# A change to a kernel

A Trainium2 kernel in raw Bass. Each change is traced through the code before it is run; then its result is given, and at the end why.

## The inputs

The reference program's inputs, by name, type and shape:

~~~text
L0_attn_a_X: float32 [8, 512, 128]
L0_attn_a_w_qkv: float32 [128, 3072]
L0_attn_a_w_kvkv: float32 [128, 4096]
L0_attn_a_w_out: float32 [1024, 128]
L0_attn_a_b_out: float32 [128]
L0_attn_b_Wq: float32 [6, 128, 128]
L0_attn_b_bq: float32 [6, 128]
L0_attn_b_Wk: float32 [6, 128, 128]
L0_attn_b_bk: float32 [6, 128]
L0_attn_b_Wv: float32 [6, 128, 128]
L0_attn_b_bv: float32 [6, 128]
L0_attn_b_Wo: float32 [6, 128, 128]
L0_attn_b_bo: float32 [6, 128]
L0_attn_b_omega: float32 [6, 8, 8]
L0_attn_b_g1: float32 [6, 128]
L0_attn_b_be1: float32 [6, 128]
L0_attn_b_W1: float32 [6, 128, 512]
L0_attn_b_bf1: float32 [6, 512]
L0_attn_b_W2: float32 [6, 512, 128]
L0_attn_b_bf2: float32 [6, 128]
L0_attn_b_g2: float32 [6, 128]
L0_attn_b_be2: float32 [6, 128]
L0_ffn_gate_w: float32 [16, 128]
L0_ffn_expert_bias: float32 [16]
L0_ffn_w_gate: float32 [16, 128, 128]
L0_ffn_w_up: float32 [16, 128, 128]
L0_ffn_w_down: float32 [16, 128, 128]
L0_ffn_shared_gate_w: float32 [128, 128]
L0_ffn_shared_up_w: float32 [128, 128]
L0_ffn_shared_down_w: float32 [128, 128]
~~~

## The kernel

This version passes the check below. Parts that the changes do not touch are left out, as marked.

~~~python
from contextlib import ExitStack
import concourse.bass as bass
import concourse.mybir as mybir
import numpy as np
F32 = mybir.dt.float32
BF16 = mybir.dt.bfloat16
F32R = mybir.dt.float32r
ALU = mybir.AluOpType
ACT = mybir.ActivationFunctionType
AX = mybir.AxisListType
P = 128
TILES = 4
SEQ = TILES * P
LN_EPS = 1e-5
STAGES = ("a", "ffn", "b", "ffn")
def norm_block(nc, mem, groups, attention, tag, loads=None):
    with ExitStack() as ctx:
        def sb(name, shape, dt=F32):
            return ctx.enter_context(nc.sbuf_tensor(tag + name, shape, dt))
        def sem(name):
            return ctx.enter_context(nc.semaphore(tag + name))
        N = groups * TILES
# ... lines 23 to 27 left out
        if attention:
            xn = [sb(f"xn{i}", [P, TILES, P]) for i in range(2)]
            ps_t = [ctx.enter_context(nc.psum_tensor(tag + f"ps_t{i}", [P, 512], F32)) for i in range(2)]
# ... lines 31 to 33 left out
        def tile(ap, g, c):
            return ap[:, (g * TILES + c) * P:(g * TILES + c + 1) * P]
# ... lines 36 to 38 left out
                def _(sp):
                    x_in, tables, rest = loads
                    for g in range(groups):
                        sp.dma_start(*x_in(g)).then_inc(x_loaded[g], 16)
                    for dst, src in tables:
                        sp.dma_start(dst, src).then_inc(tables_loaded, 16)
                    for dst, src in rest:
                        sp.dma_start(dst, src).then_inc(mem["rest_loaded"], 16)
                    sp.wait_ge(tables_loaded, 16 * len(tables))
# ... lines 48 to 99 left out
                def _(pe):
                    pe.wait_ge(tables_loaded, 16 * len(loads[1]))
                    for g in range(groups):
                        pe.wait_ge(xn_done, (g + 1) * TILES)
                        if g >= 2:
                            pe.wait_ge(xT_done, g - 1)
                        for c in range(TILES):
                            t = nc.tensor.transpose(ps_t[g % 2][:, c * P:(c + 1) * P], xn[g % 2][:, c, :], mem["ident"][:])
                        t.then_inc(turned, 1)
                @block.scalar
                def _(act):
                    for g in range(groups):
                        act.wait_ge(turned, g + 1)
                        nc.scalar.copy(mem["xT"][:, g * SEQ:(g + 1) * SEQ], ps_t[g % 2][:]).then_inc(xT_done, 1)
def fills(plan, steps, bank):
    return sum(plan.FILLS[step].split().count(bank) for step in steps)
class Slot:
    def __init__(self, plan, steps, passed, slots, group, layer, parity, new_weights=False, build=None, final=False):
        self.plan = plan
        self.steps = steps
        self.passed, self.slots = passed, slots
        self.group = group
        self.layer = layer
        self.new_weights = new_weights
        self.build, self.final = build, final
        self.shift = 0 if steps is plan.LEAD else 1
        self.parity = parity
        self.parity_in = (parity + self.shift) % 2
    def of(self, phase):
        return self.group + {"in": self.shift, "mix": 0, "out": -1}[phase]
    def fill(self, bank, step):
        plan = self.plan
        n = sum(fills(plan, p, bank) for p in self.passed) + fills(plan, self.steps[:self.steps.index(step)], bank)
        return self.slots * fills(plan, plan.SLOT, bank) + n
def pipeline(e, plan, weights_in, weights_out, body, order=None):
    def run(slot, sequence):
        for step in slot.steps if order is None else [step for step in order if plan.joins(step, slot.steps)]:
            if step != "weights":
                body(step, slot, sequence)
            elif slot.build is not None:
                weights_in(slot.build, slot)
    B, once = plan.B, [plan.LEAD, plan.FIRST]
    weights_in(0, None)
    run(Slot(plan, plan.LEAD, [], 0, 0, 0, 0, new_weights=True), {"in": 0, "next": 1})
    run(Slot(plan, plan.FIRST, once[:1], 0, 0, 0, 0), {"in": 1, "next": 2})
    def layer(l, final):
        g = l * B
        def slot(z, parity, **more):
            return Slot(plan, plan.SLOT, once, g + (z - 1), g + z, l, parity, **more)
        weights_out(l, slot(1, 1, final=final))
        for z in range(1, B - 2):
            run(slot(z, z % 2), {"in": z + 1, "next": z + 2, "out": z - 1})
        run(slot(B - 2, 0, build=None if final else l + 1), {"in": B - 1, "next": B, "out": B - 3})
        if final:
            run(Slot(plan, plan.TAIL, once, g + (B - 2), g + (B - 1), l, 1), {"out": B - 2})
            run(Slot(plan, plan.END, once + [plan.TAIL], g + (B - 2), g + B, l, 0), {"out": B - 1})
        else:
            run(slot(B - 1, 1, new_weights=True), {"in": 0, "next": 1, "out": B - 2})
            run(slot(B, 0), {"in": 1, "next": 2, "out": B - 1})
    for l in range(plan.LAYERS):
        layer(l, l == plan.LAYERS - 1)
def sequence_of(tokens, z):
    return tokens[:, z * SEQ:(z + 1) * SEQ] if isinstance(z, int) else tokens[:, bass.ds(z * SEQ, SEQ)]
class AttentionPlan:
    SLOT = ("P0 T3 S0 W3 P1 inv P2 S1 L0 outs T0 P3 weights T1 L1 Xn S2 St W0 W1 Yi Ys T2 S3 W2 inc").split()
    LEAD = "X P0 P1 P2 L0 P3 L1 Xn St Yi Ys inc".split()
    ACT = "P0 T3 S0 P1 inv P2 S1 T0 P3 T1 S2 Ys T2 S3".split()
    DVE = "W3 S0 inv S1 L0 outs P3 weights L1 S2 St Ys S3 inc rot scale".split()
    FILLS = dict(X="", Xn="", Yi="", P0="a0 a1", P1="a2 a0", P2="a1 a2", L0="a0 a1", P3="a0 a1", St="a2", L1="a0 a1",
                 Ys="a0 a1", inc="a2", inv="t0", outs="a2", T0="t0", weights="", T1="t1", T2="t0 t1", T3="t0 t1",
                 **{f"S{c}": "s0 s1" for c in range(TILES)},
                 **{f"W{c}": "z" if c == TILES - 1 else "" for c in range(TILES)})
    BANKS = ["a0", "a1", "a2", "s0", "s1", "t0", "t1", "z"]
    WITH = dict(rot="Ys", scale="inc")
    END = "T3 W3 inv outs".split()
    FIRST = [step for step in SLOT if step not in ("T3", "W3", "inv", "outs")]
    TAIL = [step for step in SLOT if step[0] in "STWio" and step not in ("St", "inc")]
    def joins(self, step, steps):
        return self.WITH.get(step, step) in steps
def attention_block(nc, mem, ins, B):
    H, HD, EPS = 16, 64, 1e-8
    PAIRS = H // 2
    U = 2 * TILES
    D_MAJOR = dict(q=0, k=1, kk=2, vk=4)
    TOKEN_MAJOR = slice(2 * P, 5 * P)
    plan = AttentionPlan()
    plan.B, plan.LAYERS = B, PAIRS
    with ExitStack() as ctx:
        def sb(name, shape, dt=F32):
            return ctx.enter_context(nc.sbuf_tensor("a_" + name, shape, dt))
        def sem(name):
            return ctx.enter_context(nc.semaphore("a_" + name))
        staged = sb("staged", [P, 6 * P])
        w_hi, w_lo = sb("w_hi", [P, 5 * P], F32R), sb("w_lo", [P, 5 * P], F32R)
        w_o = sb("w_o", [P, P])
        x_hi, x_lo = sb("x_hi", [P, SEQ], F32R), sb("x_lo", [P, SEQ], F32R)
        qv = sb("qv", [P, TILES, 2, P])
        kkT = sb("kkT", [P, SEQ])
        k_own, k_swap = sb("k_own", [P, SEQ]), sb("k_swap", [P, SEQ])
        k_cos, k_sin = sb("k_cos", [P, SEQ]), sb("k_sin", [P, SEQ])
        y_own, y_swap = sb("y_own", [P, SEQ]), sb("y_swap", [P, SEQ])
        y_cos, y_sin = sb("y_cos", [P, SEQ]), sb("y_sin", [P, SEQ])
        state = sb("state", [P, TILES, HD])
        lin = [sb(f"lin{h}", [P, TILES, 2, P]) for h in range(2)]
        zk, zk_upto = sb("zk", [P, SEQ]), sb("zk_upto", [P, SEQ])
        norm2 = sb("norm2", [P, U])
        norm = sb("norm", [P, U])
        norm8 = sb("norm8", [P, U])
        tok = [sb(f"tok{i}", [P, TILES, 3 * P]) for i in range(2)]
        keys = [sb(f"keys{i}", [P, SEQ]) for i in range(2)]
# ... lines 210 to 220 left out
        ps = {k: ctx.enter_context(nc.psum_tensor("a_" + k, [P, 512], F32)) for k in ("a2", "t0", "t1", "z")}
        ps_a = ctx.enter_context(nc.psum_tensor("a_a", [P, 2, 512], F32))
        ps_s = ctx.enter_context(nc.psum_tensor("a_s", [P, 2, 512], F32))
# ... lines 224 to 226 left out
        filled = {k: sem("filled_" + k) for k in plan.BANKS}
        emptied = {k: sem("emptied_" + k) for k in plan.BANKS}
        EVENTS = dict(xcopy=2, k_swapped=32, k_cosd=1, k_sind=1, keys=1, y_swapped=32, y_parts=2, query=1, zk=1, zk_sums=1,
                      statec=2, pows=1, n8=1, scales=1, negs=4, shifts=4, inv=1, wide=1)
        PHASE = {n: "mix" if n in ("negs", "shifts") else "out" if n in ("inv", "wide") else "in" for n in EVENTS}
        s = {n: sem(n) for n in EVENTS}
        w_loaded, state_set = sem("w_loaded"), sem("state_set")
        made_in, made_out, w_built, wrapped = sem("made_in"), sem("made_out"), sem("w_built"), sem("wrapped")
        def begin(e, names):
            for n in names.split():
                e.sem_inc(s[n], 1)
        def wait(e, name, slot, n):
            e.wait_ge(s[name], slot.of(PHASE[name]) * EVENTS[name] + (n + 1))
        def wait_filled(e, bank, slot, step):
            e.wait_ge(filled[bank], slot.fill(bank, step) + 2)
        def wait_emptied(e, bank, slot, step):
            e.wait_ge(emptied[bank], slot.fill(bank, step) + 2)
        def wait_free(e, bank, slot, step):
            e.wait_ge(emptied[bank], slot.fill(bank, step) + 1)
        def wait_staged(e, hp, slot, step=None):
            e.wait_ge(w_loaded, (hp + 1) * 16)
            if slot is not None:
                for bank in ("a0", "a1", "a2"):
                    e.wait_ge(filled[bank], slot.fill(bank, step or slot.steps[0]) + 1)
            e.nop(nofuse=True)
        def rows(h):
            return slice(h * HD, (h + 1) * HD)
        with nc.Block() as block:
            @block.sync
            def _(sp):
                for n in ("k_swapped", "y_swapped"):
                    sp.sem_inc(s[n], 1)
                def load(hp):
                    sp.dma_start(staged[:], ins["pairs"][bass.ds(hp, 1), :, :].squeeze(0)).then_inc(w_loaded, 16)
                def weights_in(hp, slot):
                    if slot is None:
                        load(hp)
                def weights_out(hp, slot):
                    if not slot.final:
                        sp.wait_ge(made_in, hp + 2)
                        sp.wait_ge(made_out, hp + 2)
                        load(hp + 1)
                def swap(dst, src, done):
                    sp.dma_start(dst[0:P:2, :], src[1:P:2, :]).then_inc(done, 16)
                    sp.dma_start(dst[1:P:2, :], src[0:P:2, :]).then_inc(done, 16)
                def body(step, slot, sequence):
                    if step == "P3":
                        wait_emptied(sp, "a0", slot, "P3")
                        swap(k_swap, k_own, s["k_swapped"])
                    elif step == "Ys":
                        wait_emptied(sp, "a0", slot, "Ys")
                        swap(y_swap, y_own, s["y_swapped"])
                pipeline(sp, plan, weights_in, weights_out, body)
# ... lines 280 to 284 left out
            def _(pool):
# ... lines 286 to 289 left out
                def weights_in(hp, slot):
                    pass
                def weights_out(hp, slot):
                    pass
                def body(step, slot, sequence):
                    if step in ("X", "Xn"):
                        ahead = 2 * (step == "Xn")
                        if ahead:
                            wait_filled(pool, "a1", slot, "P3")
                            pool.nop(nofuse=True)
                        x_ = sequence_of(mem["xT"], sequence["in" if step == "X" else "next"])
# ... lines 301 to 303 left out
                        nc.gpsimd.tensor_tensor(x_lo[:], x_, x_hi[:].bitcast(F32), ALU.subtract).then_inc(s["xcopy"], 1)
                    elif step == "W3":
                        wait(pool, "inv", slot, 1)
                        pool.nop(nofuse=True)
                        nc.gpsimd.tensor_copy(inv_wide[:], inv_sum[:].unsqueeze(2).broadcast_to([P, U, HD])
                                              ).then_inc(s["wide"], 1)
                    elif step == "P3":
                        wait(pool, "k_swapped", slot, 32)
                        pool.nop(nofuse=True)
# ... lines 313 to 316 left out
                        nc.gpsimd.tensor_tensor(keys[slot.parity_in][:], k_cos[:], k_sin[:], ALU.add).then_inc(s["keys"], 1)
                    elif step == "inc":
                        wait_emptied(pool, "a2", slot, "inc")
                        pool.nop(nofuse=True)
                        nc.gpsimd.tensor_tensor(norm[:], norm2[:], mem["plus_half"][:, 0:U],
# ... lines 322 to 324 left out
            def _(pe):
                for k in plan.BANKS:
                    pe.sem_inc(filled[k], 1)
                def weights_in(hp, slot):
                    pass
                def weights_out(hp, slot):
                    pass
                def body(step, slot, sequence):
                    def free(bank):
                        wait_free(pe, bank, slot, step)
                    def ready(bank, of):
                        wait_emptied(pe, bank, slot, of)
                    def project(bank, operands, n=512):
                        free(bank)
                        for k, (w, x) in enumerate(((w_hi, x_hi), (w_hi, x_lo), (w_lo, x_hi))):
                            stationary, moving = operands(w, x)
                            t = nc.tensor.matmul(ps[bank][:, 0:n], stationary, moving, start=k == 0, stop=k == 2)
                        t.then_inc(filled[bank], 1)
                    def project_rows(bank, name):
                        at = D_MAJOR[name] * P
                        project(bank, lambda w, x: (w[:, at:at + P], x[:]))
                    def project_tokens(bank, c):
                        project(bank, lambda w, x: (x[:, c * P:(c + 1) * P], w[:, TOKEN_MAJOR]), 3 * P)
                    tokens = tok[slot.parity_in]
                    if step == "P0":
                        if slot.new_weights:
                            pe.wait_ge(made_in, slot.layer + (2 + slot.shift))
# ... lines 352 to 356 left out
                        project_rows("a1", "vk")
                    elif step == "P1":
                        project_tokens("a2", 0)
                        project_tokens("a0", 1)
                    elif step == "P2":
                        project_tokens("a1", 2)
                        project_tokens("a2", 3)
                    elif step == "P3":
                        project_rows("a0", "k")
                        project_rows("a1", "kk")
                    elif step in ("L0", "L1"):
                        half = int(step[1])
                        if half == 0:
                            ready("a0", "P0")
                            ready("a1", "P0")
                        for h in range(2):
                            free(f"a{h}")
                        for c in (2 * half, 2 * half + 1):
                            for h in range(2):
# ... lines 376 to 379 left out
                                if c % 2:
                                    t.then_inc(filled[f"a{h}"], 1)
                    elif step == "St":
                        ready("a2", "P1")
                        ready("a0", "P1")
                        ready("a1", "P2")
                        ready("a2", "P2")
                        free("a2")
                        for c in range(TILES - 1):
# ... lines 389 to 392 left out
                        t.then_inc(filled["a2"], 1)
                    elif step == "Yi":
                        for half in ("L0", "L1"):
                            for h in range(2):
                                ready(f"a{h}", half)
                        for c in range(TILES):
                            for h in range(2):
                                nc.tensor.matmul(yz[rows(h), c, :, :], tokens[:, c, h * HD:(h + 1) * HD],
                                                 lin[h][:, c, :, :], start=c % 2 == 0, stop=False, skip_group_check=True)
                    elif step == "Ys":
                        ready("a2", "St")
                        pe.nop(nofuse=True)
                        for c in range(TILES):
# ... lines 406 to 408 left out
                            if c % 2:
                                t.then_inc(filled[f"a{c // 2}"], 1)
                    elif step == "inc":
                        wait(pe, "zk_sums", slot, 1)
                        free("a2")
# ... lines 414 to 416 left out
                        t.then_inc(filled["a2"], 1)
                    elif step == "inv":
                        pe.wait_ge(s["wide"], slot.of("out") + 2)
                        free("t0")
# ... lines 421 to 424 left out
                        t.then_inc(filled["t0"], 1)
                    elif step == "outs":
                        pe.wait_ge(emptied["z"], slot.fill("z", "inv") + 1)
                        pe.wait_ge(made_out, slot.layer + 2)
                        free("a2")
# ... lines 430 to 452 left out
                    elif step[0] == "T":
                        c = int(step[1])
                        n = c + 1
                        banks = plan.FILLS[step].split()
                        for h in range(2):
                            bank, at = banks[h % len(banks)], (h * n if len(banks) == 1 else 0)
                            wait_emptied(pe, f"s{h}", slot, f"S{c}") if c < TILES - 1 else wait_free(pe, f"s{h}", slot, "T3")
                            if at == 0:
                                free(bank)
                            for j in range(n):
                                t = nc.tensor.transpose(ps[bank][:, (at + j) * P:(at + j + 1) * P],
                                                        prob[c % 2][h][:, j * P:(j + 1) * P], mem["ident"][:])
                            if len(banks) == 2 or h == 1:
                                t.then_inc(filled[bank], 1)
                    elif step[0] == "W":
                        c = int(step[1])
                        for bank in plan.FILLS[f"T{c}"].split():
                            ready(bank, f"T{c}")
                        if c == 0:
                            free("z")
                        values = tok[slot.parity if c < TILES - 1 else 1 - slot.parity]
                        for j in range(c + 1):
                            for h in range(2):
                                t = nc.tensor.matmul(ps["z"][rows(h), c * P:(c + 1) * P],
                                                     values[:, j, P + h * HD:P + (h + 1) * HD],
                                                     probT[c % 2][:, h, j * P:(j + 1) * P],
                                                     start=c == 0 and j == 0, stop=c == TILES - 1 and j == c,
                                                     skip_group_check=True)
                        if c == TILES - 1:
                            t.then_inc(filled["z"], 1)
                pipeline(pe, plan, weights_in, weights_out, body)
            @block.scalar
            def _(act):
                for k in plan.BANKS:
                    act.sem_inc(emptied[k], 1)
                act.sem_inc(made_out, 1)
                def weights_in(hp, slot):
                    pass
                def weights_out(hp, slot):
                    wait_staged(act, hp, slot)
                    nc.scalar.copy(w_o[:], staged[:, 5 * P:6 * P]).then_inc(made_out, 1)
                    act.wait_ge(made_out, hp + 2)
                    act.nop(nofuse=True)
                def body(step, slot, sequence):
                    def full(bank):
                        wait_filled(act, bank, slot, step)
                    if step == "P0":
                        for n in range(2):
                            full(f"a{n}")
                            nc.scalar.copy(qv[:, :, n, :], ps[f"a{n}"].rearrange("p (c n) -> p c n", c=TILES)
                                           ).then_inc(emptied[f"a{n}"], 1)
                    elif step in ("P1", "P2"):
                        for n, bank in enumerate(plan.FILLS[step].split()):
                            full(bank)
                            nc.scalar.copy(tok[slot.parity_in][:, 2 * (step == "P2") + n, :],
                                           ps[bank][:, 0:3 * P]).then_inc(emptied[bank], 1)
                    elif step == "P3":
                        for dst, bank in ((k_own, "a0"), (kkT, "a1")):
                            full(bank)
                            nc.scalar.copy(dst[:], ps[bank]).then_inc(emptied[bank], 1)
                    elif step == "Ys":
                        full("a0")
                        full("a1")
                        nc.scalar.copy(y_own[:].rearrange("p (c n) -> p c n", c=TILES), yz[:, :, 0, :]
                                       ).then_inc(emptied["a0"], 1)
                    elif step == "inv":
                        full("t0")
                        nc.scalar.copy(inv_rows[:], ps["t0"][:]).then_inc(emptied["t0"], 1)
                    elif step[0] == "T":
                        c = int(step[1])
                        n, banks = (c + 1) * P, plan.FILLS[step].split()
                        for i, bank in enumerate(banks):
                            hs = slice(0, 2) if len(banks) == 1 else slice(i, i + 1)
                            full(bank)
                            nc.scalar.copy(probT[c % 2][:, hs, 0:n],
                                           ps[bank][:, 0:2 * n // len(banks)].rearrange("p (h n) -> p h n", n=n)
                                           ).then_inc(emptied[bank], 1)
                    elif step[0] == "S":
                        c = int(step[1])
                        wait(act, "shifts", slot, c + 1)
                        if c == 0:
                            act.wait_ge(s["inv"], slot.of("mix") + 1)
                            act.nop(nofuse=True)
                        for h in range(2):
                            k = 2 * c + h
                            nc.scalar.activation(prob[c % 2][h][:, 0:(c + 1) * P], ps[f"s{h}"][:, 0:(c + 1) * P],
                                                 ACT.Exp, bias=shift[:, k:k + 1], scale=scale[slot.parity][:, k:k + 1],
                                                 accum_out=row_sum[:, k:k + 1]).then_inc(emptied[f"s{h}"], 1)
                pipeline(act, plan, weights_in, weights_out, body, plan.ACT)
            @block.vector
            def _(dve):
                dve.sem_inc(made_in, 1)
                begin(dve, "k_cosd y_parts query zk zk_sums statec n8 scales negs shifts inv")
                nc.vector.tensor_copy(state[:, 0, :], mem["state0"][:]).then_inc(state_set, 1)
                dve.wait_ge(state_set, 1)
                def weights_in(hp, slot):
                    wait_staged(dve, hp, slot, "weights")
                    nc.vector.tensor_copy(w_hi[:], staged[:, 0:5 * P]).then_inc(w_built, 1)
                    dve.wait_ge(w_built, hp + 1)
                    nc.vector.tensor_tensor(w_lo[:], staged[:, 0:5 * P], w_hi[:].bitcast(F32),
                                            ALU.subtract).then_inc(made_in, 1)
                def weights_out(hp, slot):
                    pass
                def body(step, slot, sequence):
                    def full(bank):
                        wait_filled(dve, bank, slot, step)
                    if step == "P3":
                        wait_emptied(dve, "a0", slot, "P3")
                        nc.vector.tensor_tensor(k_cos[:], k_own[:], mem["cos2"][:], ALU.mult).then_inc(s["k_cosd"], 1)
                    elif step in ("L0", "L1"):
                        half = int(step[1])
                        for h in range(2):
                            full(f"a{h}")
                            nc.vector.tensor_tensor(
# ... lines 567 to 569 left out
                                ALU.mult).then_inc(emptied[f"a{h}"], 1)
                    elif step == "St":
                        full("a2")
                        for c in range(TILES - 1):
# ... lines 574 to 577 left out
                            t.then_inc(s["statec"] if c < TILES - 2 else emptied["a2"], 1)
                    elif step == "Ys":
                        wait_emptied(dve, "a1", slot, "P3")
                        wait_emptied(dve, "a0", slot, "Ys")
                        nc.vector.tensor_tensor(zk[:].rearrange("p (c n) -> p c n", c=TILES), yz[:, :, 1, :],
                                                kkT[:].rearrange("p (c n) -> p c n", c=TILES),
                                                ALU.mult).then_inc(emptied["a1"], 1)
                        wait_emptied(dve, "a1", slot, "Ys")
                        nc.vector.tensor_tensor_scan(zk_upto[:], mem["ones"][:], zk[:], 0.0, ALU.mult,
                                                     ALU.add).then_inc(s["zk_sums"], 1)
                    elif step == "inc":
                        full("a2")
                        nc.vector.tensor_scalar(norm2[:], ps["a2"][:, 0:U], float(HD * HD), 0.0,
                                                ALU.add, ALU.max).then_inc(emptied["a2"], 1)
                    elif step == "rot":
                        wait_emptied(dve, "a0", slot, "Ys")
                        nc.vector.tensor_tensor(y_cos[:], y_own[:], mem["cos2"][:], ALU.mult).then_inc(s["y_parts"], 1)
                        wait(dve, "y_swapped", slot, 32)
# ... lines 596 to 606 left out
                    elif step[0] == "S":
# ... lines 608 to 614 left out
                        nc.vector.tensor_tensor(shift[:, two], neg_max[:, two], scale[slot.parity][:, two],
                                                ALU.mult).then_inc(s["shifts"], 1)
                    elif step == "W3":
                        for h in range(2):
                            wait_free(dve, f"s{h}", slot, "T3")
                        nc.vector.reciprocal(inv_sum[:], row_sum[:]).then_inc(s["inv"], 1)
                    elif step == "inv":
                        wait_emptied(dve, "t0", slot, "inv")
                        dve.wait_ge(filled["z"], slot.fill("z", "inv") + 1)
                        nc.vector.tensor_tensor(headsT[:], ps["z"][:], inv_rows[:], ALU.mult).then_inc(emptied["z"], 1)
                    elif step == "outs":
                        full("a2")
                        x4 = sequence_of(mem["x"], sequence["out"])
                        nc.vector.tensor_tensor(x4, ps["a2"][:], x4, ALU.add).then_inc(emptied["a2"], 1)
                pipeline(dve, plan, weights_in, weights_out, body, plan.DVE)
class TransformerPlan:
    SLOT = ("turn att project values Wo mapq A1 mapk h1 keys weights F1 sums S0 F2 nums A0 S1").split()
    LEAD = "turn project values mapq mapk keys sums S0 A0 S1".split()
    FIRST = "turn project values mapq A1 mapk keys weights sums S0 nums A0 S1".split()
    TAIL = "att Wo A1 h1 F1 F2 nums".split()
    END = "att Wo h1 F1 F2".split()
    DVE = "values Wo Wo_norm mapk keys weights F1 sums S0 F2 nums F2_norm S1".split()
    WITH = dict(Wo_norm="Wo", F2_norm="F2")
    FILLS = dict(weights="", turn="w0", project="w1 w0", values="n1", mapq="s0 s1", mapk="s2 s3", keys="w0 w1", sums="w0 w1",
                 S0="s0 s1 s2 s3", S1="s0 s1 s2 s3", A0="n0", A1="n1",
                 nums="w0 n1", att="n0", Wo="n0", h1="n0", F1="s0 s1 s2 s3", F2="w1")
    def joins(self, step, steps):
        return self.WITH.get(step, step) in steps
    BANKS = ["w0", "w1", "s0", "s1", "s2", "s3", "n0", "n1"]
def transformer_block(nc, mem, ins, B):
    L, H, D, FEAT, FT = 6, 16, 8, 16, 4
    V = D + 1
    EPS = 1e-6 * FEAT
    HALF = H // 2 * V
    SPAN, SPANS = P // 2, 2 * TILES
    PAD = 16
    ROOT = float(D) ** -0.25
    plan = TransformerPlan()
    plan.B, plan.LAYERS = B, L
    with ExitStack() as ctx:
        def sb(name, shape, dt=F32):
            return ctx.enter_context(nc.sbuf_tensor("t_" + name, shape, dt))
        def sem(name):
            return ctx.enter_context(nc.semaphore("t_" + name))
# ... lines 659 to 685 left out
        den = sb("den", [P, 2, TILES, 8])
        inv = sb("inv", [P, 2, TILES, 8])
        att = sb("att", [P, TILES, P])
        attT = sb("attT", [P, SEQ])
# ... lines 690 to 696 left out
        ps = {k: ctx.enter_context(nc.psum_tensor("t_" + k, [P, 512], F32)) for k in plan.BANKS}
        filled = {k: sem("filled_" + k) for k in plan.BANKS}
        emptied = {k: sem("emptied_" + k) for k in plan.BANKS}
        EVENTS = dict(o_now=1, o_bias=1, kz=4, kv_sum=3, v_tok=1, v_pad=1, den=2, inv=2,
                      stats=8, mv=8, eps=2, rstd=2, xn=8, scaled=2, h1b=1, o_new=1)
        PHASE = {n: "in" if n in ("o_now", "kz", "kv_sum", "v_tok", "v_pad") else "mix" if n in ("den", "inv") else "out"
# ... lines 703 to 708 left out
        LOADS = 6
        with nc.Block() as block:
            @block.sync
            def _(sp):
                with sp.Fori(0, L) as l:
                    for made in list(made_in.values()) + list(made_out.values()):
                        sp.wait_ge(made, l + 1)
                    for dst, name in ((next_sq, "t_sq"), (next_1, "t_w1"), (next_2, "t_w2"),
                                      (next_omega, "t_omega"), (next_cols, "t_cols")):
                        sp.dma_start(dst[:], ins[name][bass.ds(l, 1), :, :].squeeze(0)).then_inc(w_loaded, 16)
                    sp.dma_start(next_rows[:], ins["t_rows"][bass.ds(l, 1), :].squeeze(0)
                                 .partition_broadcast(P)).then_inc(w_loaded, 16)
                sp.wait_ge(w_loaded, L * 16 * LOADS)
            def begin(e, names):
                for n in names.split():
                    e.sem_inc(s[n], B + 1 if n == "o_new" else 1)
            def wait_staged(e, l, slot, step=None):
                e.wait_ge(w_loaded, (l + 1) * (16 * LOADS))
                if slot is not None:
                    for bank in ("w0", "w1", "s2", "s3"):
                        e.wait_ge(filled[bank], slot.fill(bank, step or slot.steps[0]) + 1)
                e.nop(nofuse=True)
            def wait(e, name, slot, n):
                e.wait_ge(s[name], slot.of(PHASE[name]) * EVENTS[name] + (n + 1 + (B if name == "o_new" else 0)))
            def wait_filled(e, bank, slot, step, n=0):
                e.wait_ge(filled[bank], slot.fill(bank, step) + (n + 2))
            def wait_emptied(e, bank, slot, step, n=0):
                e.wait_ge(emptied[bank], slot.fill(bank, step) + (n + 2))
            def wait_free(e, bank, slot, step, n=0):
                e.wait_ge(emptied[bank], slot.fill(bank, step) + (n + 1))
            def chunk(c):
                return slice(c * P, (c + 1) * P)
# ... lines 741 to 743 left out
                def weights_in(l, slot):
                    pass
                def weights_out(l, slot):
                    wait_staged(pool, l, slot)
                    pool.wait_ge(s["o_new"], l * B + (B + 1))
                    pool.nop(nofuse=True)
                    nc.gpsimd.tensor_copy(rows[:].rearrange("p a n -> p (a n)"), next_rows[:, P:7 * P])
                    nc.gpsimd.tensor_tensor(be1_bf2[:], next_rows[:, 3 * P:4 * P], next_rows[:, 4 * P:5 * P],
                                            ALU.add).then_inc(made_out["pool"], 1)
                    pool.wait_ge(made_out["pool"], l + 2)
                    pool.nop(nofuse=True)
                def row(n):
                    return rows[:, n, :].unsqueeze(1).broadcast_to([P, TILES, P])
# ... lines 757 to 778 left out
            def _(pe):
                for k in plan.BANKS:
                    pe.sem_inc(filled[k], 1)
                def weights_in(l, slot):
                    pass
                def weights_out(l, slot):
                    pass
                def strip(r):
                    return slice(32 * r, 32 * (r + 1))
                def scores(slot, t, parity):
                    for r in range(4):
                        wait_free(pe, f"s{r}", slot, f"S{t}")
                    pe.nop(nofuse=True)
                    for u in range(SPANS):
                        for r in range(4):
                            mm = nc.tensor.matmul(ps[f"s{r}"][:, u * SPAN:(u + 1) * SPAN],
                                                  kz[t][strip(r), u, :, :].rearrange("p h n -> p (h n)"),
                                                  phi_q[parity][t][strip(r), u * SPAN:(u + 1) * SPAN], start=True, stop=True)
                            if u == SPANS - 1:
                                mm.then_inc(filled[f"s{r}"], 1)
# ... lines 799 to 820 left out
                def body(step, slot, sequence):
                    def free(bank, n=0):
                        wait_free(pe, bank, slot, step, n)
                    def ready(bank, of, n=0):
                        wait_emptied(pe, bank, slot, of, n)
# ... lines 826 to 862 left out
                    elif step == "sums":
                        wait(pe, "v_tok", slot, 1)
                        for t_, bank in enumerate(("w0", "w1")):
# ... lines 866 to 874 left out
                            t.then_inc(filled[bank], 1)
                    elif step == "S0":
                        wait(pe, "kz", slot, 2)
                        for bank in ("s0", "s1"):
                            ready(bank, "mapq")
                        scores(slot, 0, slot.parity_in)
                    elif step == "S1":
                        wait(pe, "kz", slot, 4)
                        scores(slot, 1, slot.parity_in)
# ... lines 884 to 935 left out
            def _(act):
                for k in plan.BANKS:
                    act.sem_inc(emptied[k], 1)
                def weights_in(l, slot):
                    if slot is None:
                        act.wait_ge(ones_set, 10)
                        act.nop(nofuse=True)
                    wait_staged(act, l, slot, "weights")
                    nc.scalar.copy(w_in[:].rearrange("p a n -> p (a n)"), next_sq[:, 0:3 * P])
                    nc.scalar.copy(cols_in[:], next_cols[:, 0:2])
                    for sign in range(2):
                        def signed(ap):
                            return ap.rearrange("p (g s m) -> p g s m", s=2, m=8)[:, :, sign, :]
# ... lines 949 to 952 left out
                def weights_out(l, slot):
                    wait_staged(act, l, slot)
                    nc.scalar.copy(w_o[:], next_sq[:, 3 * P:4 * P])
                    nc.scalar.copy(cols[:], next_cols[:, 2:4 + FT]).then_inc(made_out["act"], 1)
                    act.wait_ge(made_out["act"], l + 2)
                    act.nop(nofuse=True)
                def body(step, slot, sequence):
                    def full(bank):
                        wait_filled(act, bank, slot, step)
# ... lines 962 to 1005 left out
            def _(dve):
# ... lines 1007 to 1020 left out
                def weights_in(l, slot):
                    wait_staged(dve, l, slot, "weights")
                    nc.vector.tensor_copy(bv[:], next_rows[:, 0:P]).then_inc(made_in["dve"], 1)
                    dve.wait_ge(made_in["dve"], l + 2)
                    dve.nop(nofuse=True)
                def weights_out(l, slot):
                    wait_staged(dve, l, slot)
                    nc.vector.tensor_copy(cols_v[:], next_cols[:, 2:4 + FT])
                    nc.vector.tensor_copy(w_1[:], next_1[:])
                    nc.vector.tensor_copy(w_2[:].rearrange("p a n -> p (a n)"),
                                          next_2[:]).then_inc(made_out["dve"], 1)
                    dve.wait_ge(made_out["dve"], l + 2)
                    dve.nop(nofuse=True)
                def statistics(slot, k):
                    for c in range(TILES):
                        nc.vector.bn_stats(m["stats"][:, c, :], res[:, c, :]).then_inc(s["stats"], 1)
                    wait(dve, "stats", slot, TILES * (k + 1))
                    dve.nop(nofuse=True)
                    for c in range(TILES):
                        nc.vector.bn_aggr(m["mean_var"][:, c, :], m["stats"][:, c, :]).then_inc(s["mv"], 1)
                    wait(dve, "mv", slot, TILES * (k + 1))
                    nc.vector.tensor_scalar(m["var_eps"][:], m["mean_var"][:, :, 1], LN_EPS, None,
                                            ALU.add).then_inc(s["eps"], 1)
                def normalise(slot, k):
                    wait(dve, "rstd", slot, k + 1)
                    for c in range(TILES):
                        nc.vector.tensor_scalar(m["xn"][:, c, :], res[:, c, :], m["mean_var"][:, c, 0:1],
                                                m["rstd"][:, c:c + 1], ALU.subtract,
                                                ALU.mult).then_inc(s["xn"], 1)
                def body(step, slot, sequence):
                    def full(bank):
                        wait_filled(dve, bank, slot, step)
# ... lines 1053 to 1113 left out
                    elif step == "nums":
                        for t_, bank in enumerate(("w0", "n1")):
# ... lines 1116 to 1119 left out
                            wait(dve, "den", slot, t_ + 1)
                            nc.vector.reciprocal(inv[:, t_, :, :], den[:, t_, :, :]).then_inc(s["inv"], 1)
                            wait(dve, "inv", slot, t_ + 1)
                            nc.vector.tensor_tensor(
                                att[:].rearrange("p c (t k d) -> p c t k d", t=2, k=8)[:, :, t_, :, :],
                                nums[:, :, :, 0:D], inv[:, t_, :, :].unsqueeze(3).broadcast_to([P, TILES, 8, D]),
                                ALU.mult).then_inc(emptied[bank], 1)
                    elif step == "Wo":
# ... lines 1128 to 1154 left out
                dve.sem_inc(made_out["dve"], 1)
                begin(dve, "kv_sum stats mv eps xn den inv kz v_tok v_pad")
                pipeline(dve, plan, weights_in, weights_out, body, plan.DVE)
        added = sem("added")
        with nc.Block() as block:
            @block.vector
            def _(dve):
                with dve.Fori(0, B) as b:
                    x4 = mem["x"][:, bass.ds(b * SEQ, SEQ)]
                    nc.vector.tensor_tensor(x4, x4, mem["o"][:, bass.ds(b * SEQ, SEQ)], ALU.add).then_inc(added, 1)
def moe_block(nc, mem, groups, tag):
    E, K, ROUTE_SCALE = mem["experts"], 8, 2.826
    x_all = mem["x"]
    w_gate, w_up, w_down = mem["moe_gate"], mem["moe_up"], mem["moe_down"]
    with ExitStack() as ctx:
        def sb(name, shape, dt=F32):
            return ctx.enter_context(nc.sbuf_tensor(tag + name, shape, dt))
        def bank(name):
            return ctx.enter_context(nc.psum_tensor(tag + name, [P, 512], F32))
        def sem(name):
            return ctx.enter_context(nc.semaphore(tag + name))
# ... lines 1176 to 1208 left out
        N = E + 1
        STEPS = [(w, parts[n], slice(a * P, b * P)) for a, b in ((0, 4), (4, N))
                 for n, w in enumerate((w_gate, w_up))]
        ROUTE = 3 + 3 * TILES
        with nc.Block() as block:
            def groups_by_two(e, prepare, work):
                prepare(0, 0)
                with e.Fori(0, groups // 2) as pair:
                    for parity in range(2):
                        work(pair * 2 + parity, parity)
            @block.tensor
            def _(pe):
                def turn(g):
                    pe.wait_ge(xn_done, g * TILES + TILES)
                    for c in range(TILES):
                        t = nc.tensor.transpose(ps_t[:, c * P:(c + 1) * P], xn[:, c, :], mem["ident"][:])
                    t.then_inc(turned, 1)
                def route(g):
                    pe.wait_ge(xT_done, g + 1)
                    for c in range(TILES):
                        t = nc.tensor.matmul(ps_gate[:, c * E:(c + 1) * E], xT[:, c * P:(c + 1) * P],
                                             mem["router"][:], start=True, stop=True)
                    t.then_inc(gates_done, 1)
                def prepare(g, parity):
                    turn(g)
                    route(g)
                def work(g, parity):
                    def down(e):
                        pe.wait_ge(hid_done, g * N + e + 1)
                        if e >= 2:
                            pe.wait_ge(acc_done, g * N + e - 1)
                        else:
                            pe.wait_ge(group_done, g + 1)
                        for c in range(TILES):
                            t = nc.tensor.matmul(ps_y[e % 2][:, c * P:(c + 1) * P],
                                                 hidden[e % 3][:, c * P:(c + 1) * P],
                                                 w_down[:, e * P:(e + 1) * P], start=True, stop=True)
                        t.then_inc(y_done, 1)
                    def up(bank, w, e):
                        for k, (part, x) in enumerate(((0, x_hi), (0, x_lo), (1, x_hi))):
                            t = nc.tensor.matmul(bank[:], parts[w][part][:, e * P:(e + 1) * P], x[parity][:],
                                                 start=k == 0, stop=k == 2)
                        return t
# ... lines 1252 to 1274 left out
                def copy_turned(g, parity):
                    act.wait_ge(turned, g + 1)
                    nc.scalar.copy(xT[:], ps_t[:]).then_inc(xT_done, 1)
                    nc.scalar.copy(x_hi[parity][:], ps_t[:]).then_inc(x_hi_done, 1)
                def scores(g):
                    act.wait_ge(gates_done, g + 1)
                    act.wait_ge(route_step, g * ROUTE + 1)
                    nc.scalar.activation(score[:].rearrange("p c e -> p (c e)"), ps_gate[:, 0:TILES * E],
                                         ACT.Sigmoid).then_inc(score_done, 1)
                def prepare(g, parity):
                    copy_turned(g, parity)
                    scores(g)
                def work(g, parity):
                    for e in range(N):
                        act.wait_ge(g_done, g * N + e + 1)
                        if e >= 2:
                            act.wait_ge(hid_done, g * N + e - 1)
                        nc.scalar.activation(silu[e % 2][:], ps_g[e % 2][:], ACT.Silu).then_inc(silu_done, 1)
                        if e == 8:
                            copy_turned(g + 1, 1 - parity)
                        elif e == 10:
                            scores(g + 1)
                groups_by_two(act, prepare, work)
            @block.gpsimd
            def _(pool):
                with pool.Fori(0, groups + 1) as g:
                    pool.wait_ge(eps_done, g + 1)
                    nc.gpsimd.tensor_tensor(rstd[:], var_eps[:], mem["minus_half"][:, 0:TILES],
                                            ALU.pow).then_inc(rstd_done, 1)
# ... lines 1304 to 1311 left out
                def x_tile(g, c, n=1):
                    return x_all[:, bass.ds(g * SEQ + c * P, n * P)]
# ... lines 1314 to 1330 left out
                def low(g, parity):
                    dve.wait_ge(xT_done, g + 1)
                    dve.wait_ge(x_hi_done, g + 1)
                    nc.vector.tensor_tensor(x_lo[parity][:], xT[:], x_hi[parity][:].bitcast(F32),
                                            ALU.subtract).then_inc(x_lo_done, 1)
# ... lines 1336 to 1367 left out
                def prepare(g, parity):
                    for piece in range(3):
                        normalise(g, piece)
                    low(g, parity)
                    for piece in range(5):
                        choose(g, parity, piece)
# ... lines 1374 to 1412 left out
def build(nc, ins, out, stages):
    B = ins["x"].shape[0]
    with ExitStack() as ctx:
        mem = {}
        def keep(name, shape, dt=F32):
            mem[name] = ctx.enter_context(nc.sbuf_tensor(name, shape, dt))
            return mem[name]
# ... lines 1420 to 1422 left out
        E = ins["router"].shape[1]
# ... lines 1424 to 1435 left out
        for n in ("twos_own", "state0", "lin_mask", "cos2", "sin_swap", "ones", "ident16", "future16"):
            mem[n] = tables_a.enter_context(nc.sbuf_tensor(n, list(ins[n].shape), ins[n].dtype))
            names.append(n)
        mem["xT"] = tables_a.enter_context(nc.sbuf_tensor("xT", [P, (B + 1) * SEQ], F32))
        mem["b_out4"] = tables_a.enter_context(nc.sbuf_tensor("b_out4", [P, SEQ], F32))
        mem["rest_loaded"] = ctx.enter_context(nc.semaphore("rest_loaded"))
        stored = ctx.enter_context(nc.semaphore("stored"))
        def x_in(g):
            return (mem["x"][:, g * SEQ:(g + 1) * SEQ].rearrange("p (t d) -> p t d", d=P),
                    ins["x"][g:g + 1].rearrange("b (c p) d -> p (b c) d", p=P))
# ... lines 1446 to 1465 left out
            def _(sp):
                sp.dma_start(out.rearrange("b (c p) d -> p (b c) d", p=P),
                             mem["x"][:, 0:B * SEQ].rearrange("p (t d) -> p t d", d=P)).then_inc(stored, 16)
                sp.wait_ge(stored, 16)
def lay_out(t):
# ... lines 1471 to 1478 left out
    HHD = t[f + "w_out"].shape[0]
# ... lines 1480 to 1487 left out
    L = t[f + "Wq"].shape[0]
# ... lines 1489 to 1501 left out
def feature_places():
    col = np.arange(2 * P)
    half, strip, head, sign, m = col // P, col // 32 % 4, col // 16 % 2, 1 - 2 * (col // 8 % 2), col % 8
    return 8 * half + 2 * strip + head, sign, m
def tables(HD):
# ... lines 1507 to 1520 left out
    return {
# ... lines 1522 to 1529 left out
        "ident16": np.tile(ident.reshape(2, HD, P).transpose(1, 0, 2), (2, 1, 1)).astype(bf16),
        "future16": np.tile(future.reshape(2, HD, P).transpose(1, 0, 2), (2, 1, 1)).astype(bf16),
    }
def kernel(**inputs):
    import concourse.bacc as bacc
    from concourse.bass_utils import run_bass_kernel_spmd
    t = {k: np.asarray(v) for k, v in inputs.items()}
    arrays = {k: np.ascontiguousarray(v) for k, v in lay_out(t).items()}
    nc = bacc.Bacc("TRN2", target_bir_lowering=False, num_devices=1)
    ins = {k: nc.dram_tensor("in_" + k, list(v.shape), mybir.dt.from_np(v.dtype), kind="ExternalInput").ap()
           for k, v in arrays.items()}
    out = nc.dram_tensor("out", list(arrays["x"].shape), F32, kind="ExternalOutput").ap()
    build(nc, ins, out, STAGES)
    r = run_bass_kernel_spmd(nc, [{"in_" + k: v for k, v in arrays.items()}], core_ids=[0])
    return r.results[0]["out"]
~~~

## The check

Each version is built for the chip and then run in the instruction-level simulator with its race detector on. The run must end, and the outputs must be finite and agree with the reference within bounds. A version can fail by a data race, a semaphore race, a deadlock, NaN or inf, wrong values, a read of memory that it has not written, or a refusal by the build. The simulator fills memory that was never written with NaN and refuses most reads of bytes that still belong to an earlier tile. The race detector takes semaphore waits and drains, with what follows from them, as order. Queue order serves between TensorE's matmuls and transposes, except in the row-tile case below; on another engine it does not order a compute instruction's write after an earlier compute instruction's read, whatever the distance. It also counts as data races, when nothing orders them, two engines on one PSUM bank and 32-partition quadrant, reads included; two matmuls from different row tiles of one tiling mode into one bank and quadrant; and two Pool instructions in which different Q7 cores both read or both write the same 16 partitions, the cores being counted from each operand's start partition. A wait on an engine's compute instruction covers its earlier compute instructions. Most reads of SBUF or PSUM bytes last written under another tensor's name are refused, padding included.

## Change 1, to the kernel above

~~~diff
--- before.py
+++ after.py
@@ -161,7 +161,7 @@
 def sequence_of(tokens, z):
     return tokens[:, z * SEQ:(z + 1) * SEQ] if isinstance(z, int) else tokens[:, bass.ds(z * SEQ, SEQ)]
 class AttentionPlan:
-    SLOT = ("P0 T3 S0 W3 P1 inv P2 S1 L0 outs T0 P3 weights T1 L1 Xn S2 St W0 W1 Yi Ys T2 S3 W2 inc").split()
+    SLOT = ("P0 T3 S0 P1 W3 inv P2 S1 L0 outs T0 P3 weights T1 St L1 Xn S2 W0 W1 Yi Ys T2 S3 W2 inc").split()
     LEAD = "X P0 P1 P2 L0 P3 L1 Xn St Yi Ys inc".split()
     ACT = "P0 T3 S0 P1 inv P2 S1 T0 P3 T1 S2 Ys T2 S3".split()
     DVE = "W3 S0 inv S1 L0 outs P3 weights L1 S2 St Ys S3 inc rot scale".split()
@@ -502,6 +502,9 @@
                             nc.scalar.copy(qv[:, :, n, :], ps[f"a{n}"].rearrange("p (c n) -> p c n", c=TILES)
                                            ).then_inc(emptied[f"a{n}"], 1)
                     elif step in ("P1", "P2"):
+                        if step == "P1":
+                            act.wait_ge(filled["z"], slot.fill("z", "P2") + 1)
+                            act.nop(nofuse=True)
                         for n, bank in enumerate(plan.FILLS[step].split()):
                             full(bank)
                             nc.scalar.copy(tok[slot.parity_in][:, 2 * (step == "P2") + n, :],
~~~

### Trace

1. Hunk 1 edits `AttentionPlan.SLOT`. `W3` goes from before `P1` to after it, and `St` goes from after `S2` to directly after `T1`. Touched: PE issue order, banks z, a2, a0, a1, buffers `tok`, `probT[1]`, `state`. `FIRST` and `TAIL` are derived from it; `LEAD`, `ACT`, `DVE` and `END` are fixed strings. Hunk 2 adds to ACT's `P1` a wait on `filled["z"]` at `slot.fill("z", "P2") + 1`, then a nop, before the copies into `tok[slot.parity_in]`.

2. Does P1's copy overwrite what W3 reads? In a SLOT `shift` is 1, so `parity_in = 1 - parity`. PE's W3 reads `tok[1 - slot.parity]`, the buffer that ACT writes. With W3 behind P1, `full("a2")` no longer implies W3, so the new wait has to carry it.

3. Wait value. z is filled by W3 only. `filled["z"]` starts at 1 through `pe.sem_inc`.
LEAD and FIRST have no W3, so fill is 0 and the wait is >= 1, met at once. FIRST's copy goes into tok[1], which has no earlier reader.
First SLOT (slots=0): one z lies before P2, so the wait is >= 2, reached by that slot's W3.
Middle slot (slots=5): 5+1+1 = 7, reached by the sixth W3.
The last slot that runs P1 is `slot(B - 2, 0)` of the final layer, again slots+2. TAIL and END contain no P1, and P2 exists wherever P1 runs, so `index` does not fail. The increment sits on W3's last matmul and covers its earlier ones. P2's copies follow on ACT behind the same wait. The exposure closes on the added line.

4. Can the new wait close a cycle? ACT runs P0, T3, S0, then P1. PE runs P0, T3, S0, P1, W3. PE's P1 needs a2 free, from the previous slot's `inc` on DVE, and a0 free, from ACT's P0 copy. W3 needs `ready` on t0 and t1 for T3, which ACT gives before its own P1. No bank is filled twice inside P1 (`a2 a0`). PE therefore reaches W3 without ACT's P1. S0's unprinted PE lines keep their place before P1. No cycle.

5. Semaphore race? All increments of `filled["z"]`, the initial one included, come from PE in one sequence. The threshold is monotone and nothing clears it. It is the same form as DVE's `dve.wait_ge(filled["z"], ...)`. Closed.

6. Bank counts after the W3 move. `inv`, `outs` and W0 still see one z before them: DVE's inv waits slots+2, and W0's `free("z")` wants `emptied["z"]` at slots+2, given by that DVE step. `probT[1]` is next written by ACT's T1, whose `full` is a PE T1 increment, later than W3. TAIL holds no P1 or St, so its order stays T3 S0 W3 inv.

7. St move, counts. The a2 sequence is P1, P2, P2's partner `a1`, outs, St, inc: a2 gets one from P1, one from P2, then outs, St, inc both before and after. L1 and S2 fill no a2, and St fills no a0 or a1, so every `fill` value is unchanged. `weights` stays ahead of St, so `wait_staged` does not change either.

8. Correction to step 7: a1 in P2 is not part of the a2 sequence; a2's own order is P1, P2, outs, St, inc, and the conclusion stands.

9. St's progress. It waits for P1 and P2 emptied, done by ACT before T1, and `free("a2")`, which is DVE's outs, ahead of DVE's P3. Neither depends on L1 or S2. DVE drains St later, after L1 and S2, whose PE work needs no emptied St; the first to need it is Ys. No deadlock.

10. Did anybody use St's fill as proof of L1 or S2? DVE's St writes `state`; its reader Ys belongs to the previous slot and still precedes St on PE. DVE's L1 has its own `full`, Yi waits for L0 and L1 emptied, and Pool's Xn waits for a1 at P3. DVE's Ys waits for a0 emptied at Ys, which lies behind everything. St's matmul operands are partly left out; the printed `ready` lines name the token copies only, and these precede the new position.

11. Row tiles: W3 writes z and P1 writes a2/a0; St writes a2 beside T1 on t1 and L1 on a0/a1. The swaps put no two writers in one bank without their free/emptied waits.

12. Forecast: a pass. The riskiest access is ACT's P1 copy into `tok[slot.parity_in]` against W3's read, closed by `act.wait_ge(filled["z"], slot.fill("z", "P2") + 1)`. The remaining doubt lies in the unprinted operands of St and L1.

Verdict before the run: it passes the check (chance of passing: 92 in 100).

### Result

The version passed the check. It also gave the right result on a Trainium2 chip.

## Why change 1 passed

A near version failed with a data race:

~~~text
RaceCondition: Single-core race (core 0)
READ(a_tok0) without proper synchronization with prior op WRITE(a_tok0) which is Activation instruction #46, but this READ is only synchronized with Activation instructions through #43.
Prior Instruction I-14690 : ACT TensorCopy wait:S[a_filled_a2]>=10 out=[dt.float32@a_tok0_set:[[1536, 128], [1, 384]]] in=[dt.float32@a_a2_set:[[512, 128], [1, 384]]]  update:S[a_emptied_a2]++1
[cut]
~~~

From that version to this one:

~~~diff
--- before.py
+++ after.py
@@ -503,4 +503,7 @@
                                            ).then_inc(emptied[f"a{n}"], 1)
                     elif step in ("P1", "P2"):
+                        if step == "P1":
+                            act.wait_ge(filled["z"], slot.fill("z", "P2") + 1)
+                            act.nop(nofuse=True)
                         for n, bank in enumerate(plan.FILLS[step].split()):
                             full(bank)
~~~

The easiest place to break is `tok`. In a SLOT `parity_in` is `1 - parity`, so ACT's P1 copy writes `tok[slot.parity_in]`, the buffer that PE's W3 reads as `tok[... 1 - slot.parity]`. The kernel before the change issued W3 before P1 on PE, so ACT's `full("a2")` at P1 also covered W3. With W3 moved behind P1 it no longer does. The line `act.wait_ge(filled["z"], slot.fill("z", "P2") + 1)` restores the order, since z is filled only by W3's last matmul, and a wait on it covers the earlier ones.

The near version lacks only that wait and its nop. Its message names the ACT write to `a_tok0` waiting `S[a_filled_a2]>=10`. LEAD and FIRST each fill a2 four times, so the first SLOT's P1 waits 8 + 2 = 10; that slot has parity 1, so both the copy and W3 use `tok[0]`. The message does not print the reading instruction, but W3 is the likely one. The deciding rule is the check's: a data race is two accesses that nothing orders, semaphore waits being order.

The move of `St` leaves every printed bank count unchanged, because it passes only L1, Xn and S2, none of which fills a2.

The trace in hindsight. The forecast was right. Steps 2 and 3 decided it: the same `tok` buffer on both sides, and a wait of 2 in the first SLOT, 7 at slots=5 (1 + 6 increments), 1 in LEAD and FIRST. Step 7's "P2's partner `a1`" in the a2 sequence is false; a2's order is P1, P2, outs, St, inc, as step 8 says. Step 10's "which lies behind everything" is false: T2, S3, W2 and inc follow Ys in SLOT. Steps 4, 9, 10 and 11 lean on left-out PE and DVE lines for S0, L1, St and S2. The pass settles the doubt on St's and L1's operands for this check, and the chip run gave the right result.

To carry over. To carry over: when a step that reads a double buffer is moved behind the step whose fill releases that buffer's next writer, check that the writer still waits for something that covers the read, such as an increment on the reading step or on a later compute instruction of its engine, and recount that wait's threshold for the first slots and the steady state.
